# A change to a kernel

A Trainium2 kernel in raw Bass. Each change is traced through the code before it is run; then its result is given, and at the end why.

## The inputs

From the reference program:

~~~python
kernel_name = 'mk_decoder_postln_d2_seqx_r8_df1e29'
~~~

The reference program's inputs, by name, type and shape:

~~~text
x: float32 [1, 1024, 128]
ctx_1024: float32 [1, 6404, 128]
mask_BxS2_ik0: int32 [1, 6404]
L0_attn_W_qkv: float32 [384, 128]
L0_attn_W_out: float32 [128, 128]
L0_xattn_Wq: float32 [128, 128]
L0_xattn_bq: float32 [128]
L0_xattn_Wk: float32 [128, 128]
L0_xattn_bk: float32 [128]
L0_xattn_Wv: float32 [128, 128]
L0_xattn_bv: float32 [128]
L0_xattn_Wo: float32 [128, 128]
L0_xattn_bo: float32 [128]
L0_ffn_Wqkv: float32 [6, 128, 3072]
L0_ffn_q_scale: float32 [6, 64]
L0_ffn_k_scale: float32 [6, 64]
L0_ffn_Wo: float32 [6, 1024, 128]
L0_ffn_ln_g: float32 [6, 128]
L0_ffn_ln_b: float32 [6, 128]
L0_ffn_W1: float32 [6, 128, 682]
L0_ffn_b1: float32 [6, 682]
L0_ffn_W2: float32 [6, 341, 128]
L0_ffn_b2: float32 [6, 128]
L1_attn_qkv_w: float32 [384, 128]
L1_attn_q_norm_w: float32 [8]
L1_attn_q_norm_b: float32 [8]
L1_attn_k_norm_w: float32 [8]
L1_attn_k_norm_b: float32 [8]
L1_attn_proj_w: float32 [128, 128]
L1_attn_proj_b: float32 [128]
L1_xattn_Wq: float32 [128, 1024]
L1_xattn_Wk: float32 [128, 1024]
L1_xattn_Wv: float32 [128, 1024]
L1_xattn_Wo: float32 [1024, 128]
L1_xattn_bo: float32 [128]
L1_ffn_w_gate: float32 [384, 128]
L1_ffn_w_up: float32 [384, 128]
L1_ffn_w_down: float32 [128, 384]
~~~

## The kernel

This version passes the check below. Parts that the changes do not touch are left out, as marked.

~~~python
from contextlib import ExitStack
import numpy as np
import concourse.bass as bass
from concourse import mybir
F32 = mybir.dt.float32
F32R = mybir.dt.float32r
BF16 = mybir.dt.bfloat16
ALU = mybir.AluOpType
ACT = mybir.ActivationFunctionType
AX = mybir.AxisListType
P = 128
T = 1024
D = 128
NTOK = T // P
BANK = 512
EPS = 1e-5
MASKED = -1e30
KEYS = 6404
SMALL_HEADS = 16
SMALL_DIM = D // SMALL_HEADS
GROUP = 64
WIN = 32
LDIM = 64
LHEADS = 16
LINNER = LHEADS * LDIM
LPAIRS = LHEADS // 2
SPAN = P + WIN
HID = int(D * 4 * 2 / 3)
HCH = [(0, 128), (128, 128), (256, HID - 256)]
QDIM = 384
QBLOCK = 32
ROUND = 1.5 * 2.0 ** 23
def at(i, per, c):
    return c if i is None else i * per + c
class Scope:
    def __init__(self, nc, ctx, tag):
        self.nc, self.ctx, self.tag = nc, ctx, tag
        self.sems = []
        ctx.callback(self.clear_semaphores)
    def clear_semaphores(self):
        if self.sems:
            self.nc.clear_and_free_semaphores(self.sems)
            self.nc.all_engine_barrier()
    def sb(self, name, shape, dt=F32):
        return self.ctx.enter_context(self.nc.sbuf_tensor(f"{self.tag}_{name}", shape, dt))
    def ps(self, name, shape, dt=F32):
        return self.ctx.enter_context(self.nc.psum_tensor(f"{self.tag}_{name}", shape, dt))
    def sem(self, name):
        self.sems.append(self.nc.alloc_semaphore(f"{self.tag}_{name}"))
        return self.sems[-1]
class Norm:
    def __init__(self, s, name, z, out, g, psum, ready, ready_per, work=None):
        self.z, self.out, self.ones, self.eps, self.ident, self.psum = z, out, g.mean_mat, g.eps, g.ident, psum
        self.inv = s.sb(f"{name}_inv", [P, NTOK])
        self.ready, self.ready_per = ready, ready_per
        self.dev, self.sq = work or (s.sb(f"{name}_dev", [P, T]), s.sb(f"{name}_sq", [P, T]))
        self.mean_done = s.sem(f"{name}_mean_done")
        self.dev_done = s.sem(f"{name}_dev_done")
        self.sq_done = s.sem(f"{name}_sq_done")
        self.var_done = s.sem(f"{name}_var_done")
        self.std_done = s.sem(f"{name}_std_done")
        self.inv_done = s.sem(f"{name}_inv_done")
        self.spread_done = s.sem(f"{name}_spread_done")
        self.gain_done = s.sem(f"{name}_gain_done")
        self.done = s.sem(f"{name}_done")
# ... lines 66 to 81 left out
    def vector(self, dve, i=None, gain=None, shift=None):
        dve.wait_ge(self.mean_done, at(i, 1, 1))
        dve.tensor_tensor(self.dev[:], self.z[:], self.psum[:], ALU.subtract).then_inc(self.dev_done, 1)
        dve.wait_ge(self.std_done, at(i, 1, 1))
        dve.reciprocal(self.inv[:], self.inv[:]).then_inc(self.inv_done, 1)
        dve.wait_ge(self.spread_done, at(i, 1, 1))
        if gain is None:
            dve.tensor_tensor(self.out[:], self.dev[:], self.psum[:], ALU.mult).then_inc(self.done, 1)
        else:
            dve.scalar_tensor_tensor(out=self.dev[:], in0=self.dev[:], scalar=gain, in1=self.psum[:],
                                     op0=ALU.mult, op1=ALU.mult).then_inc(self.gain_done, 1)
            dve.wait_ge(self.gain_done, at(i, 1, 1))
            dve.tensor_scalar(self.out[:], self.dev[:], shift, None, ALU.add).then_inc(self.done, 1)
    def scalar(self, act, i=None):
        act.wait_ge(self.dev_done, at(i, 1, 1))
        act.activation(self.sq[:], self.dev[:], ACT.Square).then_inc(self.sq_done, 1)
        act.wait_ge(self.var_done, at(i, 1, 1))
        act.activation(self.inv[:], self.psum[:, 0:NTOK], ACT.Sqrt, bias=self.eps[:, 0:1]).then_inc(self.std_done, 1)
# ... lines 100 to 105 left out
        def _(sp):
            sp.dma_start(g.xT[:], A["xT"]).then_inc(loaded, 16)
            sp.dma_start(g.ident[:], A["ident"]).then_inc(loaded, 16)
            sp.wait_ge(loaded, 32)
        @block.vector
        def _(dve):
            dve.memset(g.mean_mat[:], 1.0 / D)
            dve.memset(g.eps[:], EPS)
def linear_attention_stage(nc, A, g):
    BUCKET = 64
    NB = T // BUCKET
# ... lines 117 to 127 left out
        sums = s.sb("sums", [P, NB, D + 1])
# ... lines 129 to 158 left out
        heads = lambda ap: ap.rearrange("p (h e) -> p h e", e=SMALL_DIM)
        @block.sync
        def _(sp):
            sp.dma_start(w_qkv[:], A["W_qkvT"]).then_inc(loaded, 16)
            sp.dma_start(w_out[:], A["W_outT"]).then_inc(loaded, 16)
            sp.dma_start(same_head[:], A["same_head"]).then_inc(loaded, 16)
# ... lines 165 to 223 left out
            def linked(ins):
                n_link[0] += 1
                ins.then_inc(link, 1)
                dve.wait_ge(link, n_link[0])
# ... lines 228 to 264 left out
def masked_attention_stage(nc, A, g):
    NCH = A["mask_rows"].shape[0]
    with ExitStack() as outer:
# ... lines 268 to 270 left out
        with ExitStack() as ctx:
# ... lines 272 to 276 left out
            place = s.sb("place", [NCH, 1])
# ... lines 278 to 285 left out
            def _(sp):
                sp.dma_start(mask[:], A["mask_rows"]).then_inc(loaded, 16)
                sp.dma_start(consts[:], A["chunk_consts"]).then_inc(loaded, 16)
            @block.tensor
            def _(pe):
                pe.wait_ge(flag_done, 1)
                pe.matmul(small[0:NCH, 0:1], consts[:, 0:NCH], flag[:], start=True, stop=True).then_inc(place_ps, 1)
                pe.wait_ge(pick_done, 1)
                pe.matmul(small2[0:1, 0:NCH], consts[:, 2 * NCH:2 * NCH + 1], pick[:], start=True, stop=True)
                pe.matmul(small2[0:1, NCH:NCH + 1], consts[:, 2 * NCH + 1:2 * NCH + 2], flag[:],
                          start=True, stop=True, skip_group_check=True).then_inc(list_ps, 1)
            @block.vector
            def _(dve):
# ... lines 299 to 302 left out
                dve.wait_ge(place_ps, 1)
                dve.tensor_copy(place[:], small[0:NCH, 0:1]).then_inc(link, 1)
                dve.wait_ge(link, 2)
                dve.tensor_scalar(pick[:], consts[:, NCH:2 * NCH], place[:, 0:1], flag[:, 0:1],
# ... lines 307 to 311 left out
        def chunk(eng, a):
            c = eng.value_load(chunk_list[0:1, bass.ds(a, 1)], min_val=0, max_val=NCH - 1)
            return c, eng.snap(c * BANK)
        small_attention_stage(nc, A, g, "L0_xattn", g.xT, count=count, chunk=chunk)
def small_attention_stage(nc, A, g, name, q_src, k_src=None, v_src=None, count=None, chunk=None):
    G, R, W = 4, 4, P // 4
    E = SMALL_DIM
    NT = BANK // P
    NS, NX = 16 * G, 8 * G
    RING = 3
    SCALE = SMALL_DIM ** -0.5
# ... lines 323 to 327 left out
    steps = [[] for _ in range(NS)]
# ... lines 329 to 341 left out
    place = {u: n for n, u in enumerate(order)}
    NU, N0 = len(order), 2 * G
    assert NU % RING == 0
    with ExitStack() as ctx:
# ... lines 346 to 369 left out
        o_raw = s.sb("o_raw", [P, 2, BANK])
        o_new = s.sb("o_new", [P, 2, NT, R, E + 1])
        o = s.sb("o", [P, NTOK, G * R, E + 1])
        inv = s.sb("inv", [P, NTOK, G * R])
# ... lines 374 to 378 left out
        ring = s.ps("ring", [P, RING, BANK])
# ... lines 380 to 382 left out
        S = {n: s.sem(n) for n in names}
# ... lines 384 to 386 left out
        def run(eng, body):
            if count:
                with eng.Fori(0, count(eng)) as a:
                    body(lambda per, c: a * per + c, keys, keys)
            else:
                for k in range(T // BANK):
                    body(lambda per, c: k * per + c, k_src[:, cols(k)], v_src[:, cols(k)])
        N_LOADED = 16 * 8
        @block.sync
        def _(sp):
            for to, part in ((w_q, "wq"), (w_k, "wk"), (w_v, "wv"), (w_o, "wo"), (w_rows, "rows"), (bias_v, "bv"),
                             (bias_o, "bo")):
                sp.dma_start(to[:], A[f"{name}_{part}"]).then_inc(S["loaded"], 16)
            sp.dma_start(split[:], A["split_rows"]).then_inc(S["loaded"], 16)
            if count:
                with sp.Fori(0, count(sp)) as a:
                    c, start = chunk(sp, a)
                    sp.wait_ge(S["keys_free"], a + 1)
                    sp.dma_start(keys[:], A["ctxT"][:, bass.ds(start, BANK)]).then_inc(S["chunk_in"], 16)
                    sp.dma_start(m_int[W:W + 1, :], A["mask_rows"][bass.ds(c, 1), :]).then_inc(S["chunk_in"], 16)
        @block.tensor
        def _(pe):
            pe.wait_ge(S["loaded"], N_LOADED)
            pe.wait_ge(S["set_up"], 2)
            for n in range(G):
                for h in range(2):
                    l = 2 * n + h
                    if l >= RING:
                        pe.wait_ge(S["ring_free"], l - RING + 1)
                    pe.matmul(ring[:, l % RING, :], w_q[:, n, :], q_src[:, cols(h)], start=True, stop=False)
                    pe.matmul(ring[:, l % RING, :], w_rows[0:1, 0, n, :], extra[0:1, :], start=False, stop=True)\
                      .then_inc(S["ring_ps"], 1)
            def body(n_, kT, vT):
                def unit(kind, n, *arg):
                    l = place[(kind, n, *arg)]
                    to = ring[:, (N0 + l) % RING, :]
                    pe.wait_ge(S["ring_free"], n_(NU, N0 + l - RING + 1))
                    if kind == "K":
                        if n == 0:
# ... lines 426 to 435 left out
                    elif kind == "M":
                        t, r = arg
                        if (t, r) == (0, 0):
                            pe.wait_ge(S["ring_free"], n_(NU, N0 + place[("K", n)] + 1))
                        last = pe.matmul(to, q_m[rows(r), n, t * P:(t + 1) * P], k_s[rows(r), n, :],
                                         start=True, stop=True)
# ... lines 442 to 448 left out
                    elif kind == "O":
                        h = arg[0]
                        pe.wait_ge(S["acc_free"], n_(2 * G, 2 * n + h + 2))
                        for m in range(4):
                            last = pe.transpose(to[:, m * P:(m + 1) * P], o_raw[:, h, m * P:(m + 1) * P], g.ident[:])
                    last.then_inc(S["ring_ps"], 1)
                def weigh(x):
                    n, h, j = x // 8, x // 4 % 2, x % 4
                    if j == 0:
                        pe.wait_ge(S["acc_free"], n_(2 * G, 2 * n + h + 1))
                        if x == 0:
                            pe.wait_ge(S["ring_free"], n_(NU, N0 + place[("V", 1)] + 1))
                    pe.wait_ge(S["exp_done"], n_(NS, 2 * x + 2))
                    for r in range(R):
                        last = pe.matmul(acc[rows(r), :], v[:, j, R * n + r, :], p[:, 2 * (x % 2) + r // 2, r % 2, :],
                                         start=(j == 0), stop=(j == NT - 1), skip_group_check=True)
                    last.then_inc(S["pv_done"], 1)
                for u in opening:
                    unit(*u)
                for i, step in enumerate(steps):
                    n, h, j, pair = i // 16, i // 8 % 2, i // 2 % 4, i % 2
                    if i % 8 == 0:
                        pe.wait_ge(S["ring_free"], n_(NU, N0 + place[("T", n, h)] + 1))
                    if i >= 2:
                        pe.wait_ge(S["exp_done"], n_(NS, i - 1))
# ... lines 474 to 496 left out
        def _(act):
            for l in range(N0):
                act.wait_ge(S["ring_ps"], l + 1)
                if l >= 2:
                    act.wait_ge(S["ring_free"], l - 1)
                act.activation(hi[:, l % 2, :], ring[:, l % RING, :], ACT.Copy).then_inc(S["hi_done"], 1)
            act.sem_inc(S["acc_free"], 1)
            def body(n_, kT, vT):
                for n in range(G):
                    l = place[("K", n)]
                    act.wait_ge(S["ring_ps"], n_(NU, N0 + l + 1))
                    act.wait_ge(S["ring_free"], n_(NU, N0) if n < 2 else n_(NU, N0 + place[("K", n - 2)] + 1))
                    act.activation(hi[:, n % 2, :], ring[:, (N0 + l) % RING, :], ACT.Copy).then_inc(S["hi_done"], 1)
                def keep(n, h):
                    act.wait_ge(S["pv_done"], n_(NX, 8 * n + 4 * h + 4))
                    if n:
                        act.wait_ge(S["ring_ps"], n_(NU, N0 + place[("O", n - 1, h)] + 1))
                    act.activation(o_raw[:, h, :], acc[:], ACT.Copy).then_inc(S["acc_free"], 1)
                for i in range(NS):
                    n = i // 16
# ... lines 517 to 531 left out
            act.wait_ge(S["attT_ps"], 1)
            act.activation(attT[:], flat(0), ACT.Copy).then_inc(S["attT_done"], 1)
            norm.scalar(act)
        @block.gpsimd
# ... lines 536 to 543 left out
            def body(n_, kT, vT):
                for n in range(G):
                    for h in range(2):
                        k = 2 * n + h
                        mine = o[:, NT * h:NT * h + NT, R * n:R * n + R, :]
                        old = factor[:, n % 2, 0, NT * h:NT * h + NT, :].unsqueeze(3).to_broadcast([P, NT, R, E + 1])
                        pool.wait_ge(S["new_done"], n_(2 * G, k + 1))
                        pool.tensor_tensor(mine, mine, old, ALU.mult).then_inc(S["o_sum"], 1)
                        pool.wait_ge(S["o_sum"], n_(4 * G, 2 * k + 1))
                        pool.tensor_tensor(mine, mine, o_new[:, h, :, :, :], ALU.add).then_inc(S["o_sum"], 1)
            run(pool, body)
        @block.vector
        def _(dve):
# ... lines 557 to 563 left out
            for l in range(N0):
                n, h = l // 2, l % 2
                dve.wait_ge(S["hi_done"], l + 1)
                dve.scalar_tensor_tensor(out=q_m[:, n, cols(h)], in0=hi[:, l % 2, :], scalar=split[:, 0:1],
                                         in1=ring[:, l % RING, :], op0=ALU.mult, op1=ALU.add)\
                   .then_inc(S["ring_free"], 1)
            def body(n_, kT, vT):
                if count:
# ... lines 572 to 576 left out
                links = 0
                def linked(ins):
                    nonlocal links
                    links += 1
                    ins.then_inc(S["link"], 1)
                    dve.wait_ge(S["link"], n_(3 * G, 1 + links))
                for l, (kind, n, *arg) in enumerate(order):
# ... lines 584 to 588 left out
                    else:
                        dve.wait_ge(S["ring_ps"], n_(NU, N0 + l + 1))
                    if kind == "V":
                        ins = dve.tensor_tensor(
# ... lines 593 to 602 left out
                    elif kind == "O":
# ... lines 604 to 609 left out
                        ins = dve.tensor_tensor(o_new[:, h, :, :, :], src, new, ALU.mult)
                    ins.then_inc(S["ring_free"], 1)
                    if kind == "O":
                        dve.wait_ge(S["ring_free"], n_(NU, N0 + l + 1))
                        dve.sem_inc(S["new_done"], 1)
                    if (kind, n) == ("K", G - 1):
                        dve.wait_ge(S["ring_free"], n_(NU, N0 + l + 1))
                        dve.sem_inc(S["keys_free"], 1)
                    negative = top_at[:, n % 2, :, 3 * E:P:W]
                    if kind == "M" and tuple(arg) == (NTOK - 1, R - 1):
                        dve.wait_ge(S["ring_free"], n_(NU, N0 + l + 1))
                        dve.tensor_scalar(negative, top[:, n % 2, :, :], -1.0, None, ALU.mult)\
                           .then_inc(S["neg_done"], 1)
# ... lines 623 to 631 left out
            run(dve, body)
            dve.reciprocal(inv[:], o[:, :, :, E]).then_inc(S["inv_done"], 1)
            dve.wait_ge(S["inv_done"], 1)
            dve.tensor_tensor(att[:].rearrange("p t (h e) -> p t h e", e=E), o[:, :, :, 0:E],
                              inv[:].unsqueeze(3).to_broadcast([P, NTOK, G * R, E]), ALU.mult)\
               .then_inc(S["att_done"], 1)
            dve.wait_ge(S["y_ps"], 1)
            dve.scalar_tensor_tensor(out=y[:], in0=flat(2), scalar=bias_o[:, 0:1], in1=g.xT[:], op0=ALU.add,
                                     op1=ALU.add).then_inc(S["y_done"], 1)
            norm.vector(dve)
def cross_attention_stage(nc, A, g):
    N, HEADS = KEYS, LHEADS
    chunks = [(c, min(BANK, N - c)) for c in range(0, N, BANK)]
    tiles = [(c, min(P, N - c)) for c in range(0, N, P)]
    NCH, NT, PER = len(chunks), len(tiles), BANK // P
    OWN = NCH - 4
    TAIL = N - OWN * BANK
    def key_at(e, lo):
        return lo if lo < OWN * BANK else lo + e * TAIL
    order = [*range(OWN, NCH), *range(OWN)]
    couples = [order[n:n + 2] for n in range(0, NCH, 2)]
    NK = len(couples)
    groups = [range(PER * c, PER * c + PER) for c in range(NT // PER)]
    groups += [range(PER * len(groups), NT - 1), range(NT - 1, NT)]
    NV, V_EARLY = len(groups), len(groups) - 3
    N_SUM = NT - 2
    class Part:
        def __init__(self, sums, fills, ends, values):
            steps = [[[], [], []] for _ in range(NT if sums else NCH + 3)]
            pre, mid, post = range(3)
            if ends:
                last = 3 if sums else 0
                steps[last + 1][post] += [("U", 0, 0)]
                steps[last + 4][post] += [("Y", 0, 0)]
            if fills and sums:
                steps[0][pre] += [("Q", 0, 0)]
                for n, couple in enumerate(couples):
                    steps[2 + 2 * n if couple[0] >= OWN else PER * couple[-1] + 5][pre] += [("K", n, 0)]
                for n in range(NCH * NTOK // 2):
                    steps[4 + n * 45 // (NCH * NTOK // 2)][mid] += [("M", order[n // 4], n % 4)]
                steps[NT - 2][post] += [("T", 0, 0)]
            elif fills:
                steps[0][pre] += [("Q", 0, 0)]
                for n, c in enumerate(order):
                    if n % 2 == 0:
                        steps[n + 1][pre] += [("K", n // 2, 0)]
                    steps[n + 2][mid] += [("M", c, m) for m in range(NTOK // 2)]
                steps[NCH + 2][mid] += [("T", 0, 0)]
            for v in values:
                at_step = min(v + 3, NCH + 1) if not sums else PER * v + 6 if v < V_EARLY else (3, 6, 9)[v - V_EARLY]
                steps[at_step][pre] += [("V", v, 0)]
            self.sums, self.fills, self.ends, self.values = sums, fills, ends, values
            self.place, self.freed, self.copied = {}, [], []
            self.steps = []
            for step in steps:
                out = []
                for items in step:
                    out.append([(len(self.place) + n, *item) for n, item in enumerate(items)])
                    for item in items:
                        self.place[item] = len(self.freed)
                        self.freed.append(item[0] != "V")
                self.steps.append(out)
            self.kinds = [item[0] for item in self.place]
            self.n = len(self.kinds)
            self.n_freed = sum(self.freed)
            self.n_copied = self.n - self.n_freed
    early, late = range(V_EARLY), range(V_EARLY, NV)
    first = Part(False, True, False, range(NV))
    head_0 = Part(True, True, False, ())
    odd = Part(True, True, True, early)
    even = Part(True, True, True, late)
    head_15 = Part(True, False, True, ())
    ending = Part(False, False, True, ())
    LOOPS = (HEADS - 2) // 2
    loop_n, loop_freed = odd.n + even.n, odd.n_freed + even.n_freed
    assert loop_n % 2 == 0
    with ExitStack() as ctx:
# ... lines 709 to 721 left out
        part = s.sb("part", [P, NTOK, NCH])
# ... lines 723 to 725 left out
        inv = s.sb("inv", [P, BANK])
        o_raw = s.sb("o_raw", [P, BANK])
# ... lines 728 to 731 left out
        ring = s.ps("ring", [P, 2, 2, BANK])
# ... lines 733 to 735 left out
        S = {n: s.sem(n) for n in names}
# ... lines 737 to 740 left out
        class Where:
            def __init__(self, part, i, head, n, freed, copied):
                self.part, self.i, self.head, self.e = part, i, head, head % 2
                self.n0, self.freed0, self.copied0 = n, freed, copied
            def heads(self, per, c):
                return at(self.i, 2 * per, self.head * per + c)
            def shown(self, k):
                return at(self.i, loop_n, self.n0 + k)
            def free(self, k):
                return at(self.i, loop_freed, self.freed0 + k)
            def filled(self, k):
                return at(self.i, NV, self.copied0 + k)
            def free_through(self, l):
                return self.free(sum(self.part.freed[:l + 1]) if l >= 0 else l + 1)
            def filled_through(self, l):
                return self.filled(l + 1 - sum(self.part.freed[:l + 1]))
        def run(eng, body):
            n, freed = first.n, first.n_freed
            body(Where(first, None, -1, 0, 0, 0))
            body(Where(head_0, None, 0, n, freed, NV))
            n, freed = n + head_0.n, freed + head_0.n_freed
            with eng.Fori(0, LOOPS) as i:
                body(Where(odd, i, 1, n, freed, NV))
                body(Where(even, i, 2, n + odd.n, freed + odd.n_freed, NV + len(early)))
            n, freed = n + LOOPS * loop_n, freed + LOOPS * loop_freed
            body(Where(head_15, None, HEADS - 1, n, freed, 0))
            body(Where(ending, None, HEADS, n + head_15.n, freed + head_15.n_freed, 0))
        @block.sync
        def _(sp):
# ... lines 770 to 780 left out
            with sp.Fori(0, LOOPS) as i:
                def fetch(to, name, n, sem):
                    sp.dma_start(to, A[name][bass.ds(n, 1), :, :].rearrange("o p n -> (o p) n")).then_inc(sem, 16)
                sp.wait_ge(S["copy_done"], i * (2 * NCH) + NCH)
                fetch(w_qk[:, 0, :], "L1_xattn_wqk", i * 2 + 2, S["w_even"])
                sp.wait_ge(S["v_done"], i * NV + NV)
                fetch(w_v[:], "L1_xattn_wv", i + 1, S["wv_loaded"])
                sp.wait_ge(S["copy_done"], i * (2 * NCH) + 2 * NCH)
                fetch(w_qk[:, 1, :], "L1_xattn_wqk", i * 2 + 3, S["w_odd"])
                sp.wait_ge(S["y_sum"], i * 2 + 2)
# ... lines 791 to 794 left out
        def _(pe):
            pe.wait_ge(S["set_up"], 2)
            def body(at_):
                part, e = at_.part, at_.e
                prev, nxt = 1 - e, 1 - e
                def item(l, kind, c, t):
# ... lines 801 to 803 left out
                    elif l >= 2 or part is not first:
                        pe.wait_ge(S["ring_free"], at_.free_through(l - 2))
                    if kind == "Q":
                        pe.wait_ge(S["w_odd" if nxt else "w_even"], at(at_.i, 16, 16 * ((at_.head + 1) // 2 + 1)))
# ... lines 808 to 817 left out
                    elif kind == "V":
                        if c == 0:
                            pe.wait_ge(S["wv_loaded"], at(at_.i, 16, 16 if part is first else 32))
                        if part is first:
                            pe.wait_ge(S["ctx_loaded"], 16 * (order.index(min(c, NCH - 1)) + 1))
                        for m, tile in enumerate(groups[c]):
                            lo, size = tiles[tile]
# ... lines 825 to 847 left out
                    elif kind == "Y":
                        pe.wait_ge(S["wo_odd" if prev else "wo_even"], at(at_.i, 16, 16 * ((at_.head - 1) // 2 + 1)))
                        pe.wait_ge(S["o_done"], at_.heads(1, 1))
                        for h in range(2):
                            half = slice(h * GROUP, (h + 1) * GROUP)
                            last = pe.matmul(ring[:, b, h, :], w_o[half, prev, :], o[half, :], start=True, stop=True)
                    last.then_inc(S["ring_ps"], 1)
                def weigh(t, e, before):
                    lo, size = tiles[t]
                    pe.wait_ge(S["exp_done"], at_.heads(2 * NT, 2 * (before + t + 1)))
                    for h in range(2):
                        last = pe.matmul(acc[h * GROUP:(h + 1) * GROUP, :], v[0:size, t, e * GROUP:(e + 1) * GROUP],
                                         p_full[0:size, t % 3, cols(h)], start=(t == 0), stop=(t == NT - 1),
                                         skip_group_check=True)
                    last.then_inc(S["pv_done"], 1)
                for j, (pre, mid, post) in enumerate(part.steps):
                    for it in pre:
                        item(*it)
                    if part.sums:
                        lo, size = tiles[j]
                        lo = key_at(e, lo)
                        if j == 0:
                            pe.wait_ge(S["copy_done"], at_.heads(NCH, NCH))
                            pe.wait_ge(S["ring_free"], at_.free(0))
                        for h in range(2):
                            n = 2 * j + h
# ... lines 874 to 883 left out
                    if part.sums and j >= 1:
                        if j == 1:
                            if at_.head:
                                pe.wait_ge(S["acc_free"], at_.heads(1, 0))
                            pe.wait_ge(S["v_done"], at(at_.i, NV, NV if at_.head <= 1 else NV + V_EARLY)
                                       if part is not head_15 else (LOOPS + 1) * NV)
                        if part is even and j == groups[V_EARLY][0] + 1:
                            pe.wait_ge(S["v_done"], at(at_.i, NV, 2 * NV))
                        weigh(j - 1, e, 0)
                    for it in post:
                        item(*it)
            run(pe, body)
            norm.tensor(pe, c=HEADS + 1)
        @block.scalar
        def _(act):
            act.wait_ge(S["set_up"], 2)
            def body(at_):
                part, e = at_.part, at_.e
                nxt = 1 - e
                hi = 0
                for j, (pre, _, _) in enumerate(part.steps):
                    copies = []
                    for l, kind, c, t in pre:
                        b = (at_.n0 + l) % 2
                        act.wait_ge(S["ring_ps"], at_.shown(l + 1))
                        if kind == "Q":
                            hi += 1
                            act.activation(q_hh[:, nxt, :].rearrange("p (a b) -> p a b", a=2), ring[:, b, :, :],
                                           ACT.Copy).then_inc(S["hi_done"], 1)
                        elif kind == "K":
                            hi += 1
                            for m, chunk in enumerate(couples[c]):
                                lo, width = chunks[chunk]
                                lo = key_at(nxt, lo)
                                half = slice(m * GROUP, (m + 1) * GROUP)
                                act.activation(k_up[GROUP:P, (2 * c + m) % 6, 0:width], ring[half, b, 0, 0:width],
                                               ACT.Copy)
                                last = act.activation(k_hl[0:GROUP, lo:lo + width], ring[half, b, 0, 0:width],
                                                      ACT.Copy)
                                copies.append((lo, width, hi))
                            last.then_inc(S["hi_done"], 1)
                        elif kind == "V":
                            if part is odd:
                                act.wait_ge(S["pv_done"], at_.heads(NT, groups[c][-1] + 1))
# ... lines 928 to 948 left out
                    if part.ends and j == 0:
                        act.wait_ge(S["pv_done"], at_.heads(NT, 0))
                        act.wait_ge(S["o_done"], at_.heads(1, 0))
                        act.activation(o_raw[:], acc[:], ACT.Copy).then_inc(S["acc_free"], 1)
                    for lo, width, n in copies:
                        act.wait_ge(S["hi_done"], at_.heads(NK + 1, NK + 1 + n))
# ... lines 955 to 959 left out
        def _(pool):
            cells = ((k_h1[GROUP:P, :], 0.0), (k_h1[GROUP:GROUP + 1, :], 1.0), (q_lm[GROUP:P, :, :], 0.0))
            for n, (ap, value) in enumerate(cells):
                if n:
                    pool.wait_ge(S["pool_set"], n)
                pool.memset(ap.bitcast(F32), value).then_inc(S["pool_set"], 1)
            pool.wait_ge(S["pool_set"], len(cells))
            pool.sem_inc(S["set_up"], 1)
        @block.vector
        def _(dve):
            dve.memset(ones[:], 1.0).then_inc(S["set_up"], 1)
            dve.wait_ge(S["set_up"], 2)
            dve.sem_inc(S["o_done"], 1)
            dve.wait_ge(S["consts"], 16)
            dve.tensor_scalar(y[:], g.xT[:], bias_o[:, 0:1], None, ALU.add).then_inc(S["y_sum"], 1)
            def body(at_):
                part_, e = at_.part, at_.e
                prev, nxt = 1 - e, 1 - e
                hi = 0
                for j, step in enumerate(part_.steps):
                    if part_.ends and j == (2 if part_.sums else 0):
                        last = tiles[NT - 1][1]
                        dve.wait_ge(S["exp_done"], at_.heads(2 * NT, 0))
                        dve.wait_ge(S["sum_done"], at_.heads(N_SUM, 0))
                        dve.tensor_tensor(p_sum[0:last, prev, :], p_sum[0:last, prev, :], p_full[0:last, (NT - 1) % 3, :],
                                          ALU.add).then_inc(S["fold_done"], 1)
                    for l, kind, c, t in [it for items in step for it in items]:
                        b = (at_.n0 + l) % 2
                        if kind == "V":
                            continue
                        if kind in "QK":
                            hi += 1
                            dve.wait_ge(S["hi_done"], at_.heads(NK + 1, NK + 1 + hi))
                        else:
                            dve.wait_ge(S["ring_ps"], at_.shown(l + 1))
                        if kind == "Q":
                            pair = lambda ap: ap.rearrange("p (a b) -> p a b", a=2)
                            ins = dve.tensor_tensor(pair(q_lm[0:GROUP, nxt, :]), ring[0:GROUP, b, :, :],
                                                    pair(q_hh[0:GROUP, nxt, :]), ALU.subtract)
                        elif kind == "K":
                            for m, chunk in enumerate(couples[c]):
                                lo, width = chunks[chunk]
                                lo = key_at(nxt, lo)
                                high = k_up[GROUP:P, (2 * c + m) % 6, 0:width] if m else k_hl[0:GROUP, lo:lo + width]
                                ins = dve.tensor_tensor(k_hl[GROUP:P, lo:lo + width],
                                                        ring[m * GROUP:(m + 1) * GROUP, b, 0, 0:width], high,
                                                        ALU.subtract)
                        elif kind == "M":
                            ins = dve.tensor_reduce(part[:, 2 * t:2 * t + 2, c], ring[:, b, :, 0:chunks[c][1]], AX.X,
                                                    ALU.max)
                        elif kind == "T":
                            ins = dve.tensor_scalar(q_lm[GROUP:GROUP + 1, nxt, :].rearrange("p (a b) -> p a b", a=2),
                                                    ring[GROUP:GROUP + 1, b, :, :], -1.0, None, ALU.mult)
                        elif kind == "U":
                            ins = dve.reciprocal(inv[:], ring[:, b, 0, :])
                        elif kind == "Y":
                            dve.wait_ge(S["y_sum"], at_.heads(1, 0))
                            dve.tensor_tensor(y[:], y[:], ring[:, b, :, :].rearrange("p a b -> p (a b)"), ALU.add)\
                               .then_inc(S["y_sum"], 1)
                            dve.wait_ge(S["y_sum"], at_.heads(1, 1))
                            ins = None
                            dve.sem_inc(S["ring_free"], 1)
                        if ins is not None:
                            ins.then_inc(S["ring_free"], 1)
                        if kind == "U":
                            dve.wait_ge(S["ring_free"], at_.free_through(l))
                            dve.wait_ge(S["acc_free"], at_.heads(1, 0))
                            dve.tensor_tensor(o[:], o_raw[:], inv[:], ALU.mult).then_inc(S["o_done"], 1)
                        if kind == "M" and (c, t) == (order[-1], NTOK // 2 - 1):
                            dve.wait_ge(S["ring_free"], at_.free_through(l))
                            dve.tensor_reduce(top[:], part[:], AX.X, ALU.max).then_inc(S["top_done"], 1)
                    if part_.sums and j >= 2:
                        dve.wait_ge(S["exp_done"], at_.heads(2 * NT, 2 * j))
                        if j == 2:
                            dve.wait_ge(S["o_done"], at_.heads(1, 1 if at_.head == 0 else 0))
                            first_in = p_full[:, 0, :]
                        else:
                            dve.wait_ge(S["sum_done"], at_.heads(N_SUM, j - 2))
                            first_in = p_sum[:, e, :]
                        dve.tensor_tensor(p_sum[:, e, :], first_in, p_full[:, (j - 1) % 3, :], ALU.add)\
                           .then_inc(S["sum_done"], 1)
            run(dve, body)
            norm.vector(dve)
def small_heads_prologue(nc, A, g):
    HD = SMALL_HEADS * 2
    with ExitStack() as ctx:
        s = Scope(nc, ctx, "pre")
        w_qk = s.sb("w_qk", [P, 2 * D])
        gain = s.sb("gain", [P, 2 * D])
        shift = s.sb("shift", [P, 2 * D])
        qk = s.sb("qk", [P, NTOK, 2 * D])
        sq = s.sb("sq", [P, NTOK, 2 * D])
        mean = s.sb("mean", [P, NTOK * HD])
        std = s.sb("std", [P, NTOK * HD])
        kmean = s.sb("kmean", [P, 1])
        qk_ps = s.ps("qk_ps", [P, 4, BANK])
        tr_ps = s.ps("tr_ps", [P, 2 * T])
        loaded = s.sem("loaded")
        qk_done = s.sem("qk_done")
        link = s.sem("link")
        dev_done = s.sem("dev_done")
        sq_done = s.sem("sq_done")
        var_done = s.sem("var_done")
# ... lines 1063 to 1066 left out
        heads = lambda ap: ap.rearrange("p t (h e) -> p (t h) e", e=SMALL_DIM)
        spread = lambda ap: ap.unsqueeze(2).to_broadcast([P, NTOK * HD, SMALL_DIM])
        @block.sync
        def _(sp):
            sp.dma_start(w_qk[:], A["L1_w_qkT"]).then_inc(loaded, 16)
            sp.dma_start(gain[:], A["L1_gain"]).then_inc(loaded, 16)
            sp.dma_start(shift[:], A["L1_shift"]).then_inc(loaded, 16)
        @block.tensor
        def _(pe):
            pe.wait_ge(loaded, 48)
            for t in range(NTOK):
                pe.matmul(qk_ps[:, t // 2, (t % 2) * 2 * D:(t % 2 + 1) * 2 * D], g.xT[:, t * P:(t + 1) * P],
                          w_qk[:], start=True, stop=True, skip_group_check=True).then_inc(qk_done, 1)
            pe.wait_ge(normed, 1)
            for a in range(2):
                for t in range(NTOK):
                    last = pe.transpose(tr_ps[:, a * T + t * P:a * T + (t + 1) * P], qk[:, t, a * D:(a + 1) * D],
                                        g.ident[:])
                last.then_inc(tr_done, 1)
        @block.scalar
        def _(act):
            act.wait_ge(dev_done, 1)
            act.activation(sq[:], qk[:], ACT.Square).then_inc(sq_done, 1)
            act.wait_ge(var_done, 1)
            act.activation(std[:], std[:], ACT.Sqrt, bias=g.eps[:, 0:1], scale=1.0 / SMALL_DIM).then_inc(std_done, 1)
        @block.vector
        def _(dve):
            n_link = [0]
            def linked(ins):
                n_link[0] += 1
                ins.then_inc(link, 1)
                dve.wait_ge(link, n_link[0])
            dve.wait_ge(qk_done, NTOK)
# ... lines 1100 to 1118 left out
def local_stage(nc, A, g):
    L = A["L0_ffn_w"].shape[0]
    with ExitStack() as ctx:
# ... lines 1122 to 1161 left out
        S = {n: s.sem(n) for n in names}
# ... lines 1163 to 1167 left out
        NP = LPAIRS
        PR = 4 * NTOK
        UN = NP // 2
        UNITS = UN * NTOK
        STEPS = 2 * UNITS
        TR = 4 + 2 * UN
        NH = len(HCH)
# ... lines 1175 to 1199 left out
        def prepare_tensor(t):
            return {-4: ([("k", t)], []), -1: ([("q", t)], []), 2: ([("v", t)], []), 3: ([("x", t)], []), 6: ([], ["k", "q"])}
        def preparing(step):
            t = step // NP + 1
            return [(u, step - NP * (u - 1)) for u in (t, t + 1) if 0 <= u < NTOK and step - NP * (u - 1) >= -4]
# ... lines 1205 to 1218 left out
        def attention(units, prepare):
            for step in range(-NP - 4, STEPS + 8):
                if step >= -1:
                    units(step)
                for t, p in preparing(step):
                    prepare(t, p)
# ... lines 1225 to 1348 left out
        def _(act):
            act.wait_ge(S["setup"], 4)
            with act.Fori(0, L) as i:
                def prepare(t, p):
                    if p in (-3, 0):
# ... lines 1354 to 1358 left out
                        act.activation(sind[:, w, :], pr[:], ACT.Square).then_inc(S["sq_done"], 1)
                        act.activation(qk[:, w, :], pr[:], ACT.Copy).then_inc(S["copy_done"], 1)
                    if p == 2:
                        act.wait_ge(S["ss_done"], i * (2 * NTOK) + (2 * t + 2))
                        act.activation(ss[:], ss[:], ACT.Sqrt).then_inc(S["root_done"], 1)
                    if p == 3:
                        act.wait_ge(S["pr_ps"], i * PR + (pr_at["v", t] + 1))
                        if t >= 3:
                            act.wait_ge(S["o_ps"], i * UNITS + UN * (t - 2))
                        act.activation(v[:, t % 3, :], pr[:], ACT.Copy).then_inc(S["v_done"], 1)
                        act.wait_ge(S["pr_ps"], i * PR + (pr_at["x", t] + 1))
                        act.activation(v_more[:, t % 3, :, :], pr[:, 0:4 * LDIM].rearrange("p (u e) -> p u e", e=LDIM),
                                       ACT.Copy).then_inc(S["v_done"], 1)
                    if p == 6:
                        for b in range(2):
# ... lines 1374 to 1381 left out
                    if p == 6:
                        for b in range(2):
                            x = tr_at["q", t, b]
                            act.wait_ge(S["tr_ps"], i * (TR * NTOK) + (x + 1))
                            act.activation(qT[:, t % 2, 4 * b:4 * b + 4, :],
                                           tr[:, x % 2, :].rearrange("p (c q) -> p c q", q=P),
                                           ACT.Copy).then_inc(S["tr_free"], 1)
                def units(step):
                    x = step // 2
# ... lines 1391 to 1394 left out
                    if step % 2 and 0 <= x < UNITS:
                        n = tr_at["p", x]
                        act.wait_ge(S["tr_ps"], i * (TR * NTOK) + (n + 1))
                        if x >= 2:
                            act.wait_ge(S["o_ps"], i * UNITS + (x - 1))
                        act.activation(pT[:, x % 2, :], tr[:, n % 2, :], ACT.Copy).then_inc(S["tr_free"], 1)
                        n = tr_at["e", x]
                        act.wait_ge(S["tr_ps"], i * (TR * NTOK) + (n + 1))
                        act.activation(pT2[:, x % 2, :], tr[:, n % 2, 0:P], ACT.Copy).then_inc(S["tr_free"], 1)
                    x = (step - 5) // 2
                    if step % 2 and 0 <= x < UNITS:
# ... lines 1406 to 1426 left out
            def make_tables(scales_before):
                pool.wait_ge(loaded["scales"], scales_before + 16)
                for n in range(4):
                    last = pool.tensor_tensor(tab[:, n, :, :], rope[:, n, :, :],
                                              scales[:, n, :].unsqueeze(1).to_broadcast([P, NTOK, LDIM]), ALU.mult)
                last.then_inc(S["tab_done"], 1)
# ... lines 1433 to 1451 left out
                def units(step):
                    x = (step - 1) // 2
                    if step % 2 and 0 <= x < UNITS:
                        pool.wait_ge(S["inv_done"], i * UNITS + (x + 1))
                        if x >= 4:
                            pool.wait_ge(S["tr_ps"], i * (TR * NTOK) + (tr_at["e", x - 4] + 1))
                        for lo, first, width in ((0, 0, P), (4 * P, P, WIN)):
                            to = weights_n[:, x % 4, lo:lo + 4 * width].rearrange("p (c k) -> p c k", c=4)
                            last = pool.tensor_tensor(to, probs[:, x % 4, :, first:first + width],
                                                      rinv[:, x % 4, :].unsqueeze(2).to_broadcast([P, 4, width]),
                                                      ALU.mult)
                        last.then_inc(S["p_done"], 1)
# ... lines 1464 to 1479 left out
            def shift_x():
                dve.tensor_copy(xs[0:64, WIN:WIN + T], g.xT[0:64, :])
                dve.tensor_copy(xs[64:P, WIN + 1:WIN + T], g.xT[64:P, 0:T - 1]).then_inc(S["xs_done"], 1)
# ... lines 1483 to 1489 left out
                    def sum_squares(w):
                        dve.wait_ge(S["sq_done"], at_n(w))
                        dve.tensor_reduce(ss[:, w, :], heads(sind[:, w, :]), AX.X, ALU.add).then_inc(S["ss_done"], 1)
                    def times_cos(w):
                        dve.wait_ge(S["copy_done"], at_n(w))
                        if t:
                            dve.wait_ge(S["tr_ps"], i * (TR * NTOK) + (tr_at["qk"[w], t - 1, 1] + 1))
                        dve.tensor_tensor(heads(cosd[:, w, :]), heads(pr[:]),
                                          tab[:, 2 * w, t, :].unsqueeze(1).to_broadcast([P, LHEADS, LDIM]), ALU.mult)\
                           .then_inc(S["cos_done"], 1)
                    def normalise(w):
                        dve.wait_ge(S["add_done"], at_n(w))
                        dve.tensor_tensor(heads(cosd[:, w, :]), heads(cosd[:, w, :]),
                                          ss[:, w, :].unsqueeze(2).to_broadcast([P, LHEADS, LDIM]), ALU.mult)\
                           .then_inc(S["rot_done"], 1)
# ... lines 1505 to 1560 left out
def quantised_stage(nc, A, g):
    NQ = QDIM // P
    with ExitStack() as ctx:
# ... lines 1564 to 1572 left out
        part = s.sb("part", [P, 2])
# ... lines 1574 to 1580 left out
        S = {n: s.sem(n) for n in names}
# ... lines 1582 to 1584 left out
        def _(sp):
            for n, name in enumerate(("q_gate", "q_up", "q_down")):
                sp.dma_start(raw[:, n * QDIM:(n + 1) * QDIM], A[name]).then_inc(S["loaded"], 16)
            sp.wait_ge(norm.done, 1)
            sp.dma_start(A["outT"], x[:]).then_inc(S["stored"], 16)
            sp.wait_ge(S["stored"], 16)
# ... lines 1591 to 1617 left out
        def _(act):
            for n in range(3):
                act.wait_ge(S["tr_ps"], n + 1)
                act.activation(wT[:, n * NQ:(n + 1) * NQ, :],
                               tr[:, 0:NQ * P].rearrange("p (c o) -> p c o", o=P), ACT.Copy).then_inc(S["wT_done"], 1)
            act.wait_ge(S["sig_in"], 1)
            act.activation(sig[:], gate[:], ACT.Sigmoid).then_inc(S["sig_done"], 1)
            norm.scalar(act)
        @block.gpsimd
        def _(pool):
            for n in range(5):
                pool.wait_ge(S["top_in"], n + 1)
                pool.partition_all_reduce(top[:], part[:, 0:1], P, bass.bass_isa.ReduceOp.max)\
                    .then_inc(S["top_done"], 1)
# ... lines 1632 to 1634 left out
            def linked(ins):
                n_link[0] += 1
                ins.then_inc(S["link"], 1)
                dve.wait_ge(S["link"], n_link[0])
            def rounded(dst, src, factor, low, high, step_size):
                linked(dve.tensor_scalar(dst, src, factor, ROUND, ALU.mult, ALU.add))
                linked(dve.tensor_scalar(dst, dst, ROUND, low, ALU.subtract, ALU.max))
                linked(dve.tensor_scalar(dst, dst, high, step_size, ALU.min, ALU.mult))
            n_top = [0]
            def act_qdq(src, dst, axis):
                dve.tensor_reduce(part[:, 0:1], src, axis, ALU.max, apply_absolute_value=True)\
                   .then_inc(S["top_in"], 1)
                n_top[0] += 1
                dve.wait_ge(S["top_done"], n_top[0])
                linked(dve.tensor_scalar(step[:, 0:1], top[:], 1.0 / 32767.0, 1e-12, ALU.mult, ALU.max))
                linked(dve.reciprocal(step[:, 1:2], step[:, 0:1]))
                rounded(dst, src, step[:, 1:2], -32768.0, 32767.0, step[:, 0:1])
# ... lines 1652 to 1714 left out
                def _(sp):
                    sp.dma_start(A["outT"], g.xT[:]).then_inc(stored, 16)
                    sp.wait_ge(stored, 16)
def layouts(x):
# ... lines 1719 to 1739 left out
    def small_heads(name, wq, bq, wk, bk, wv, bv, wo, bo):
        def thrice(w):
            w = w.reshape(-1, 4, 4, 1, SMALL_DIM)
            out = np.concatenate([np.repeat(w, 3, axis=3), np.zeros_like(w)], axis=3)
            return out.reshape(-1, 4, P).astype(np.float32)
# ... lines 1745 to 1751 left out
        a[name + "_bv"], a[name + "_bo"] = np.tile(bv, (P, 1)), col(bo)
# ... lines 1753 to 1757 left out
    for name, kind in (("L1_gain", "w"), ("L1_shift", "b")):
        a[name] = np.tile(np.concatenate([np.tile(x[f"L1_attn_{n}_norm_{kind}"], SMALL_HEADS) for n in "qk"]), (P, 1))
# ... lines 1760 to 1763 left out
    a["L1_xattn_wo2"] = np.tile(x["L1_xattn_Wo"].reshape(LHEADS, GROUP, D), (1, 2, 1))
# ... lines 1765 to 1776 left out
    inv = np.float32(1.0) / scale
# ... lines 1778 to 1783 left out
    L = x["L0_ffn_Wqkv"].shape[0]
# ... lines 1785 to 1805 left out
def kernel(**inputs):
    import concourse.bacc as bacc
    from concourse.bass_utils import run_bass_kernel_spmd
    arrays = layouts(inputs)
    nc = bacc.Bacc("TRN2", target_bir_lowering=False, num_devices=1)
    A = {k: nc.dram_tensor(f"in_{k}", v.shape, mybir.dt.from_np(v.dtype), kind="ExternalInput").ap()
         for k, v in arrays.items()}
    A["outT"] = nc.dram_tensor("outT", (D, T), F32, kind="ExternalOutput").ap()
    decoder(nc, A, "ABCDEF")
    r = run_bass_kernel_spmd(nc, [{f"in_{k}": v for k, v in arrays.items()}], core_ids=[0])
    return np.ascontiguousarray(r.results[0]["outT"].T)[None]
~~~

## The check

Each version is built for the chip and then run in the instruction-level simulator with its race detector on. The run must end, and the outputs must be finite and agree with the reference within bounds. A version can fail by a data race, a semaphore race, a deadlock, NaN or inf, wrong values, a read of memory that it has not written, or a refusal by the build. The simulator fills memory that was never written with NaN and refuses most reads of bytes that still belong to an earlier tile. The race detector takes semaphore waits and drains, with what follows from them, as order. Queue order serves between TensorE's matmuls and transposes, except in the row-tile case below; on another engine it does not order a compute instruction's write after an earlier compute instruction's read, whatever the distance. It also counts as data races, when nothing orders them, two engines on one PSUM bank and 32-partition quadrant, reads included; two matmuls from different row tiles of one tiling mode into one bank and quadrant; and two Pool instructions in which different Q7 cores both read or both write the same 16 partitions, the cores being counted from each operand's start partition. A wait on an engine's compute instruction covers its earlier compute instructions. Most reads of SBUF or PSUM bytes last written under another tensor's name are refused, padding included.

## Change 1, to the kernel above

~~~diff
--- before.py
+++ after.py
@@ -655,6 +655,7 @@
     groups += [range(PER * len(groups), NT - 1), range(NT - 1, NT)]
     NV, V_EARLY = len(groups), len(groups) - 3
     N_SUM = NT - 2
+    PIECES = 4
     class Part:
         def __init__(self, sums, fills, ends, values):
             steps = [[[], [], []] for _ in range(NT if sums else NCH + 3)]
@@ -662,11 +663,11 @@
             if ends:
                 last = 3 if sums else 0
                 steps[last + 1][post] += [("U", 0, 0)]
-                steps[last + 4][post] += [("Y", 0, 0)]
+                steps[last + 1 + PIECES + 1][post] += [("Y", 0, 0)]
             if fills and sums:
                 steps[0][pre] += [("Q", 0, 0)]
                 for n, couple in enumerate(couples):
-                    steps[2 + 2 * n if couple[0] >= OWN else PER * couple[-1] + 5][pre] += [("K", n, 0)]
+                    steps[2 + 3 * n if couple[0] >= OWN else PER * couple[-1] + 5][pre] += [("K", n, 0)]
                 for n in range(NCH * NTOK // 2):
                     steps[4 + n * 45 // (NCH * NTOK // 2)][mid] += [("M", order[n // 4], n % 4)]
                 steps[NT - 2][post] += [("T", 0, 0)]
@@ -678,8 +679,9 @@
                     steps[n + 2][mid] += [("M", c, m) for m in range(NTOK // 2)]
                 steps[NCH + 2][mid] += [("T", 0, 0)]
             for v in values:
-                at_step = min(v + 3, NCH + 1) if not sums else PER * v + 6 if v < V_EARLY else (3, 6, 9)[v - V_EARLY]
+                at_step = min(v + 3, NCH + 1) if not sums else PER * v + 7 if v < V_EARLY else (7, 11, 15)[v - V_EARLY]
                 steps[at_step][pre] += [("V", v, 0)]
+            self.fold_step = last + 1 if ends else None
             self.sums, self.fills, self.ends, self.values = sums, fills, ends, values
             self.place, self.freed, self.copied = {}, [], []
             self.steps = []
@@ -903,6 +905,10 @@
                 hi = 0
                 for j, (pre, _, _) in enumerate(part.steps):
                     copies = []
+                    if part.ends and j == part.fold_step + 1:
+                        l = part.place[("U", 0, 0)]
+                        act.wait_ge(S["ring_ps"], at_.shown(l + 1))
+                        act.activation(inv[:], ring[:, (at_.n0 + l) % 2, 0, :], ACT.Copy).then_inc(S["inv_done"], 1)
                     for l, kind, c, t in pre:
                         b = (at_.n0 + l) % 2
                         act.wait_ge(S["ring_ps"], at_.shown(l + 1))
@@ -983,9 +989,12 @@
                         dve.wait_ge(S["sum_done"], at_.heads(N_SUM, 0))
                         dve.tensor_tensor(p_sum[0:last, prev, :], p_sum[0:last, prev, :], p_full[0:last, (NT - 1) % 3, :],
                                           ALU.add).then_inc(S["fold_done"], 1)
+                    if part_.ends and j == part_.fold_step + 1:
+                        dve.wait_ge(S["inv_done"], at_.heads(PIECES + 1, -PIECES))
+                        dve.sem_inc(S["ring_free"], 1)
                     for l, kind, c, t in [it for items in step for it in items]:
                         b = (at_.n0 + l) % 2
-                        if kind == "V":
+                        if kind in "UV":
                             continue
                         if kind in "QK":
                             hi += 1
@@ -1010,8 +1019,6 @@
                         elif kind == "T":
                             ins = dve.tensor_scalar(q_lm[GROUP:GROUP + 1, nxt, :].rearrange("p (a b) -> p a b", a=2),
                                                     ring[GROUP:GROUP + 1, b, :, :], -1.0, None, ALU.mult)
-                        elif kind == "U":
-                            ins = dve.reciprocal(inv[:], ring[:, b, 0, :])
                         elif kind == "Y":
                             dve.wait_ge(S["y_sum"], at_.heads(1, 0))
                             dve.tensor_tensor(y[:], y[:], ring[:, b, :, :].rearrange("p a b -> p (a b)"), ALU.add)\
@@ -1021,10 +1028,6 @@
                             dve.sem_inc(S["ring_free"], 1)
                         if ins is not None:
                             ins.then_inc(S["ring_free"], 1)
-                        if kind == "U":
-                            dve.wait_ge(S["ring_free"], at_.free_through(l))
-                            dve.wait_ge(S["acc_free"], at_.heads(1, 0))
-                            dve.tensor_tensor(o[:], o_raw[:], inv[:], ALU.mult).then_inc(S["o_done"], 1)
                         if kind == "M" and (c, t) == (order[-1], NTOK // 2 - 1):
                             dve.wait_ge(S["ring_free"], at_.free_through(l))
                             dve.tensor_reduce(top[:], part[:], AX.X, ALU.max).then_inc(S["top_done"], 1)
@@ -1038,6 +1041,13 @@
                             first_in = p_sum[:, e, :]
                         dve.tensor_tensor(p_sum[:, e, :], first_in, p_full[:, (j - 1) % 3, :], ALU.add)\
                            .then_inc(S["sum_done"], 1)
+                    if part_.ends and 1 <= j - part_.fold_step <= PIECES:
+                        quarter = slice((j - part_.fold_step - 1) * P, (j - part_.fold_step) * P)
+                        dve.reciprocal(inv[:, quarter], inv[:, quarter]).then_inc(S["inv_done"], 1)
+                    if part_.ends and j == part_.fold_step + PIECES:
+                        dve.wait_ge(S["inv_done"], at_.heads(PIECES + 1, 0))
+                        dve.wait_ge(S["acc_free"], at_.heads(1, 0))
+                        dve.tensor_tensor(o[:], o_raw[:], inv[:], ALU.mult).then_inc(S["o_done"], 1)
             run(dve, body)
             norm.vector(dve)
 def small_heads_prologue(nc, A, g):
~~~

### Trace

1. The diff, hunk by hunk.
 - `PIECES = 4` is added.
 - Y moves from `last + 4` to `last + 6`. The second own K couple moves from `2 + 2 * n` to `2 + 3 * n`.
 - V moves to `PER * v + 7` (early) and 7, 11, 15 (late). `self.fold_step = last + 1` is added.
 - ScalarE gains a Copy of the U bank of `ring` into `inv`, with `inv_done` +1.
 - VectorE gains, at `fold_step + 1`, a wait on `inv_done` and `dve.sem_inc(S["ring_free"], 1)`. U leaves its item loop, so the `reciprocal` from PSUM goes.
 - The block after U goes, and with it the waits on `ring_free` (`free_through(l)`) and `acc_free`.
 - Four quarter reciprocals of `inv` [128, 128] are added, then waits on `inv_done` and `acc_free` and the product into `o`.

2. Constants. KEYS = 6404 gives NCH = 13, NT = 51, last tile 4 rows, OWN = 9, `order` = 9..12, 0..8. The couples are [9,10], [11,12], [0,1], [2,3], [4,5], [6,7], [8], so NK = 7. NV = 14, V_EARLY = 11, N_SUM = 49. With sums, `last` = 3 and `fold_step` = 4; in `ending`, `last` = 0 and `fold_step` = 1. Y is at step 9 (51 steps) or step 6 (16 steps). Both exist.

3. Do K and V still precede their use? K couple 1 is at step 5. M for chunk 11 starts at n = 8, step 4 + 360 // 52 = 10. K couple 0 is at step 2, and its M begins at step 4. Early V 0 is at step 7 and V 10 at step 47. ScalarE waits `pv_done` through tile 4v + 3, weighed at step 4v + 4, so there is no cycle. Late V is at 7, 11, 15 of `even`, while PE waits for `2 * NV` at step 45. Item counts are unchanged, so `assert loop_n % 2 == 0` and the ring parity stand.

4. Are the `inv_done` values right? Each head with an end adds 1 (ScalarE) + 4 (VectorE) = 5. For head 1, i = 0, `at_.heads(PIECES + 1, -PIECES)` is 5 - 4 = 1, the copy. The second wait, `heads(5, 0)`, is 5. Head 2 asks 6 and 10. In a later trip i adds 10. For `ending`, head 16, the values are 76 and 80, after 15 earlier heads gave 75. The counts close. The `names` list is left out, so membership of `inv_done` is not visible.

5. Can the ScalarE copy overwrite `inv` while the earlier product still reads it? ScalarE at j == 0 of a part with ends runs `act.wait_ge(S["o_done"], at_.heads(1, 0))`. For head 2 this is 2: the initial `sem_inc` plus head 1's product. The previous read is finished by that line.

6. Quarters. Steps 5, 6, 7, 8 give j - fold_step - 1 = 0..3, slices 0:128 to 384:512, all written by the copy first. The product runs at the end of step 8 behind the wait for 5. PE's Y at step 9 waits `o_done` `heads(1, 1)`. VectorE at step 8 needs `exp_done` 16 for that head, which, like its other waits there, comes before PE's Y, so no deadlock appears. Operands are SBUF fp32, and a ScalarE read of PSUM into SBUF is legal.

7. Is the order of `ring_free` preserved? In `odd`, step 4 holds mid M(9,0), M(9,1) and post U. Call their indices u-2, u-1, u. Step 5 holds K1 at u+1 and M(9,2) at u+2. VectorE now issues, in this order: the M(9,0) reduce with `ring_free` +1, the M(9,1) reduce with `ring_free` +1, the step 4 `p_sum` add with `sum_done` +1, the wait for `inv_done`, then `dve.sem_inc(S["ring_free"], 1)`. The issue order matches the index order.

8. Issue order is not completion order for such an increment. The Trainium skill's PSUM page says that a sequencer-only semaphore op waits only for dispatch of prior engine instructions, so it can fire while they are in flight. Is the M(9,1) reduce known to be complete when the `sem_inc` runs? The wait before it needs the ScalarE copy, which needs `ring_ps` of U, which needs PE's item U. That item waited `at_.free_through(l - 2)`, which is through u-2 = M(9,0). M(9,1) at u-1 is not included.

9. Does another wait cover M(9,1)? After it VectorE waits, in step 4, for `exp_done` and `sum_done` at `j - 2` = 2, which is the step 3 add, issued before M(9,1). The step 4 add's own increment is not waited for before the `sem_inc`. The `fold_done` add is at step 2, earlier still. A `p_full` reuse guard could not rest on the step 4 add yet: VectorE reads tile 3 there, slot 0, reused by tile 6. The U branch of `item` on PE is partly left out; the printed lines give no cover.

10. Who can be misled? PE's K1 at u+1 waits `free_through(u - 1)`. Let F be the count through M(9,0); the wait is for F + 1. Two increments can meet it: M(9,1)'s completion, or the loose `sem_inc` for U. If the latter lands first, K1 overwrites the ring slot (same parity as u-1) that the M(9,1) `tensor_reduce` is still reading. The removed code did not have this: U's increment sat on `dve.reciprocal`, an engine instruction behind the reduce. The Y branch, which also uses `sem_inc` on `ring_free`, first runs `dve.wait_ge(S["y_sum"], at_.heads(1, 1))` on its own preceding add, and that covers the earlier reduces.

11. Other parts. `even` repeats the `odd` pattern. `head_15` and `ending` have no M before U, and Y's own wait orders what precedes, so the fault sits in the loop. Later increments are ordered after the `sem_inc`, and the fault lies in the increments before it.

12. Weighing. Counts, steps, the `inv` reuse and the values hold. The one open ordering is the U increment of `ring_free` against M(9,1)'s increment, met first at step 5 of `odd`, where PE's wait for K1 can be satisfied by either. The bank overwrite would only follow from that ambiguous wait. The forecast is a semaphore race; the residual doubt is a hidden wait in PE's U branch, or a detector that treats the increment as queued behind the reduce.

Verdict before the run: it fails with a semaphore race (chance of passing: 35 in 100).

### Result

The version failed with a semaphore race.

~~~text
SemaphoreRace: DVE (I-16773) increments semaphore 110:xat_ring_free from 126 to 127 and is not ordered after PE (I-11257)'s wait for it >= 126, which can be met by DVE (I-16760) (incremented it to 126) and also by this update: on hardware the wait may pass after either.
~~~

## Trying a fix

Step 10 found it: 122 increments precede `odd`; Q, K0, M(9,0) and M(9,1) make 126, and U's `sem_inc` makes 127. PE (I-11257) waits for 126 before K1. VectorE must first wait for `ring_free` through the item before U.

~~~diff
--- before.py
+++ after.py
@@ -992,4 +992,5 @@
                     if part_.ends and j == part_.fold_step + 1:
                         dve.wait_ge(S["inv_done"], at_.heads(PIECES + 1, -PIECES))
+                        dve.wait_ge(S["ring_free"], at_.free_through(part_.place[("U", 0, 0)] - 1))
                         dve.sem_inc(S["ring_free"], 1)
                     for l, kind, c, t in [it for items in step for it in items]:
~~~

The new wait asks for 126 in `odd`, so the increment to 127 follows every increment that PE's wait counts. All of these come from earlier VectorE work, so no cycle arises. In `head_15` and `ending`, U has place 0 and `free_through(-1)` gives the count before the part. The other waits on `inv_done` and `o_done` recount well; the remaining risk is a second fault in left-out lines touched by the moved K and V items. Chance of passing: 82 in 100.

The patched version passed the check.

The run confirms that `ring_free` is ordered and that no other fault shows in the simulator; the patched version was not run on a chip. The wait cures the fault. VectorE gives up only queueing past its reduces before U's increment, and all hunks of the change stay. Waiting for the step 4 add's `sum_done` would serve in the loop too. In `head_15` and `ending` the wait adds no needed order. In `head_15`, PE has already waited for `at_.free(0)` at j == 0, before its item U; in `ending`, the wait of `head_15`'s Y orders what precedes.

## Why change 1 failed

An increment beyond the count waited for is safe when it is ordered after the wait, or after the increments that the wait counted. U's bare increment had neither order; the patch supplies the second. Before the change it rode on `dve.reciprocal`, an engine instruction queued behind the reduces. On a chip K 1 could overwrite M(9,1)'s ring slot during the reduce (not run).

The trace in hindsight. The forecast before the first run was right. Steps 8 and 10 decided it, and both hold: the first found M(9,1) outside the chain of waits behind `inv_done`, the second named the K 1 wait that two increments can meet.

Steps 9 and 12 left open a hidden wait in PE's partly omitted U branch, and a detector that might treat the increment as queued behind the reduce. The result settles both: the pair is reported unordered. Step 4's doubt whether `inv_done` is in `names` closes too, since the version built and ran. Step 10's remark that Y's bare `sem_inc` is covered by its `y_sum` wait fits the patched version, which leaves it alone.

Step 11 reaches a true conclusion, but its reason is false for `head_15`. The last `ring_free` increment before that U is the one of T in `even`, which comes after Y in `even`, and the Y of `head_15` comes after U. What orders it is PE's wait for `at_.free(0)` at j == 0.

To carry over. When a semaphore increment moves from an engine instruction to a bare `sem_inc`, look at each wait that counts earlier increments of that semaphore. A bare increment beyond the count waited for is safe when it is ordered after that wait, or after the increments that the wait counts. A wait on another engine's result supplies this only if its chain reaches that wait or the last of those increments.
